# Final rotation evacuation and output stores regrouped across engines, with per-trip helper dispatch unrolled into branches

A Trainium2 kernel in raw Bass, reviewed for correctness before it was run.

## The reference

~~~python
import numpy as np
import jax
import jax.numpy as jnp
def _softmax(x, axis=-1):
    return jax.nn.softmax(x, axis=axis)
def _gelu(x):
    return jax.nn.gelu(x, approximate=True)
def _silu(x):
    return jax.nn.silu(x)
def _sigmoid(x):
    return jax.nn.sigmoid(x)
def _layernorm(x, axis=-1, eps=1e-05):
    m = jnp.mean(x, axis=axis, keepdims=True)
    v = jnp.var(x, axis=axis, keepdims=True)
    return (x - m) / jnp.sqrt(v + eps)
def _scatter_add(tgt, idx, src, axis=0):
    return tgt.at[idx].add(src)
def _segment_sum(src, seg, n):
    return jax.ops.segment_sum(src, seg, n)
kernel_name = 'mk_cond_seq_d2_seqx_r8_fc58ea'
def setup_inputs(seed: int=0):
    np.random.seed(seed)
    _w = jnp.asarray
    def _rec_inputs():
        import jax
        import jax.numpy as jnp
        _rk = jax.random.key(seed)
        x = -0.0002928 + 1 * jax.random.normal(jax.random.fold_in(_rk, 1), (2, 512, 128), jnp.float32)
        _lenS = 512 - jax.random.randint(jax.random.fold_in(_rk, 7), (2,), 0, max(1, 512 // 4) + 1, jnp.int32)
        _lenS2 = 512 - jax.random.randint(jax.random.fold_in(_rk, 8), (2,), 0, max(1, 512 // 4) + 1, jnp.int32)
        itok_B_6_14 = jax.random.randint(jax.random.fold_in(_rk, 11), (2,), 6, 15, jnp.int32)
        condB_theta = jax.random.uniform(jax.random.fold_in(_rk, 12), (2,), jnp.float32, 0.0, 0.983423)
        condB_phi = jax.random.uniform(jax.random.fold_in(_rk, 13), (2,), jnp.float32, 0.0, 0.961312)
        return (x, itok_B_6_14, condB_theta, condB_phi)
    x, itok_B_6_14, condB_theta, condB_phi = _rec_inputs()
    def _L0_cond_setup():
        import jax, jax.numpy as jnp
        import numpy as np
        D = 128
        E = 8
        FF = 512
        TOPK = 2
        S = 32
        SE = 64
        SH = 128
        B, T = (2, 256)
        def _forward(x, subject_ids, ln_g, ln_b, subj_emb, hyp_w1, hyp_b1, hyp_w2, hyp_b2, sty_w1, sty_b1, sty_w2, sty_b2, router_w, exp_w1, exp_b1, exp_w2, exp_b2):
            mu = x.mean(-1, keepdims=True)
            var = x.var(-1, keepdims=True)
            h = (x - mu) * jax.lax.rsqrt(var + 1e-05) * ln_g + ln_b
            m_t = h.mean(1, keepdims=True)
            v_t = h.var(1, keepdims=True)
            h_norm = (h - m_t) * jax.lax.rsqrt(v_t + 1e-08)
            se = subj_emb[subject_ids]
            hyp = jax.nn.relu(se @ hyp_w1 + hyp_b1) @ hyp_w2 + hyp_b2
            sty = jax.nn.relu(hyp @ sty_w1 + sty_b1) @ sty_w2 + sty_b2
            gamma, beta = jnp.split(sty, 2, axis=-1)
            gamma = jax.nn.softplus(gamma) + 1e-08
            h = h_norm * gamma[:, None, :] + beta[:, None, :]
            h_flat = h.reshape(-1, D)
            probs = jax.nn.softmax(h_flat @ router_w, axis=-1)
            gates, idx = jax.lax.top_k(probs, TOPK)
            gates = gates / gates.sum(-1, keepdims=True)
            N = h_flat.shape[0]
            combine = jnp.zeros((N, E), h_flat.dtype).at[jnp.arange(N)[:, None], idx].add(gates)
            hid = jax.nn.relu(jnp.einsum('nd,edf->nef', h_flat, exp_w1) + exp_b1)
            eout = jnp.einsum('nef,efd->ned', hid, exp_w2) + exp_b2
            y = jnp.einsum('ned,ne->nd', eout, combine)
            return x + y.reshape(x.shape)
        key = jax.random.key(seed)
        ks = jax.random.split(key, 16)
        n = lambda k, sh, s=0.02: jax.random.normal(k, sh, dtype=jnp.float32) * s
        return {'x': jax.random.normal(ks[0], (B, T, D), dtype=jnp.float32), 'subject_ids': jax.random.randint(ks[1], (B,), 0, S), 'ln_g': jnp.ones((D,), jnp.float32), 'ln_b': jnp.zeros((D,), jnp.float32), 'subj_emb': n(ks[2], (S, SE)), 'hyp_w1': n(ks[3], (SE, SH), 1.0 / np.sqrt(SE)), 'hyp_b1': jnp.zeros((SH,), jnp.float32), 'hyp_w2': n(ks[4], (SH, SH), 1.0 / np.sqrt(SH)), 'hyp_b2': jnp.zeros((SH,), jnp.float32), 'sty_w1': n(ks[5], (SH, SH // 2), 1.0 / np.sqrt(SH)), 'sty_b1': jnp.zeros((SH // 2,), jnp.float32), 'sty_w2': n(ks[6], (SH // 2, 2 * D), 1.0 / np.sqrt(SH // 2)), 'sty_b2': jnp.zeros((2 * D,), jnp.float32), 'router_w': n(ks[7], (D, E), 1.0 / np.sqrt(D)), 'exp_w1': n(ks[8], (E, D, FF), 1.0 / np.sqrt(D)), 'exp_b1': jnp.zeros((E, FF), jnp.float32), 'exp_w2': n(ks[9], (E, FF, D), 1.0 / np.sqrt(FF)), 'exp_b2': jnp.zeros((E, D), jnp.float32)}
    _L0_cond_all = _L0_cond_setup()
    _L0_cond_in = {k: v for k, v in _L0_cond_all.items() if k in ('ln_g', 'ln_b', 'subj_emb', 'hyp_w1', 'hyp_b1', 'hyp_w2', 'hyp_b2', 'sty_w1', 'sty_b1', 'sty_w2', 'sty_b2', 'router_w', 'exp_w1', 'exp_b1', 'exp_w2', 'exp_b2')}
    del _L0_cond_all
    def _L1_cond_setup():
        import jax, jax.numpy as jnp
        import numpy as np
        key = jax.random.key(seed)
        k1, k2, k3 = jax.random.split(key, 3)
        B, N, D = (16, 512, 128)
        embeddings = jax.random.normal(k1, (B, N, D), dtype=jnp.float32)
        theta = jax.random.uniform(k2, (B,), dtype=jnp.float32)
        phi = jax.random.uniform(k3, (B,), dtype=jnp.float32)
        return {'embeddings': embeddings, 'theta': theta, 'phi': phi}
    _L1_cond_all = _L1_cond_setup()
    _L1_cond_in = {k: v for k, v in _L1_cond_all.items() if k in ()}
    del _L1_cond_all
    return {'x': x, 'itok_B_6_14': itok_B_6_14, 'condB_theta': condB_theta, 'condB_phi': condB_phi, 'L0_cond_ln_g': _L0_cond_in['ln_g'], 'L0_cond_ln_b': _L0_cond_in['ln_b'], 'L0_cond_subj_emb': _L0_cond_in['subj_emb'], 'L0_cond_hyp_w1': _L0_cond_in['hyp_w1'], 'L0_cond_hyp_b1': _L0_cond_in['hyp_b1'], 'L0_cond_hyp_w2': _L0_cond_in['hyp_w2'], 'L0_cond_hyp_b2': _L0_cond_in['hyp_b2'], 'L0_cond_sty_w1': _L0_cond_in['sty_w1'], 'L0_cond_sty_b1': _L0_cond_in['sty_b1'], 'L0_cond_sty_w2': _L0_cond_in['sty_w2'], 'L0_cond_sty_b2': _L0_cond_in['sty_b2'], 'L0_cond_router_w': _L0_cond_in['router_w'], 'L0_cond_exp_w1': _L0_cond_in['exp_w1'], 'L0_cond_exp_b1': _L0_cond_in['exp_b1'], 'L0_cond_exp_w2': _L0_cond_in['exp_w2'], 'L0_cond_exp_b2': _L0_cond_in['exp_b2']}
def reference(x, itok_B_6_14, condB_theta, condB_phi, L0_cond_ln_g, L0_cond_ln_b, L0_cond_subj_emb, L0_cond_hyp_w1, L0_cond_hyp_b1, L0_cond_hyp_w2, L0_cond_hyp_b2, L0_cond_sty_w1, L0_cond_sty_b1, L0_cond_sty_w2, L0_cond_sty_b2, L0_cond_router_w, L0_cond_exp_w1, L0_cond_exp_b1, L0_cond_exp_w2, L0_cond_exp_b2):
    import jax
    import jax.numpy as jnp
    def _L0_cond_ref(x, subject_ids, ln_g, ln_b, subj_emb, hyp_w1, hyp_b1, hyp_w2, hyp_b2, sty_w1, sty_b1, sty_w2, sty_b2, router_w, exp_w1, exp_b1, exp_w2, exp_b2):
        import jax, jax.numpy as jnp
        import numpy as np
        D = 128
        E = 8
        FF = 512
        TOPK = 2
        S = 32
        SE = 64
        SH = 128
        B, T = (2, 256)
        def _forward(x, subject_ids, ln_g, ln_b, subj_emb, hyp_w1, hyp_b1, hyp_w2, hyp_b2, sty_w1, sty_b1, sty_w2, sty_b2, router_w, exp_w1, exp_b1, exp_w2, exp_b2):
            mu = x.mean(-1, keepdims=True)
            var = x.var(-1, keepdims=True)
            h = (x - mu) * jax.lax.rsqrt(var + 1e-05) * ln_g + ln_b
            m_t = h.mean(1, keepdims=True)
            v_t = h.var(1, keepdims=True)
            h_norm = (h - m_t) * jax.lax.rsqrt(v_t + 1e-08)
            se = subj_emb[subject_ids]
            hyp = jax.nn.relu(se @ hyp_w1 + hyp_b1) @ hyp_w2 + hyp_b2
            sty = jax.nn.relu(hyp @ sty_w1 + sty_b1) @ sty_w2 + sty_b2
            gamma, beta = jnp.split(sty, 2, axis=-1)
            gamma = jax.nn.softplus(gamma) + 1e-08
            h = h_norm * gamma[:, None, :] + beta[:, None, :]
            h_flat = h.reshape(-1, D)
            probs = jax.nn.softmax(h_flat @ router_w, axis=-1)
            gates, idx = jax.lax.top_k(probs, TOPK)
            gates = gates / gates.sum(-1, keepdims=True)
            N = h_flat.shape[0]
            combine = jnp.zeros((N, E), h_flat.dtype).at[jnp.arange(N)[:, None], idx].add(gates)
            hid = jax.nn.relu(jnp.einsum('nd,edf->nef', h_flat, exp_w1) + exp_b1)
            eout = jnp.einsum('nef,efd->ned', hid, exp_w2) + exp_b2
            y = jnp.einsum('ned,ne->nd', eout, combine)
            return x + y.reshape(x.shape)
        return _forward(x, subject_ids, ln_g, ln_b, subj_emb, hyp_w1, hyp_b1, hyp_w2, hyp_b2, sty_w1, sty_b1, sty_w2, sty_b2, router_w, exp_w1, exp_b1, exp_w2, exp_b2)
    def _L1_cond_ref(embeddings, theta, phi):
        import jax, jax.numpy as jnp
        import numpy as np
        B, N, D = embeddings.shape
        e = embeddings.reshape(B, N, D // 4, 4)
        ct = jnp.cos(theta)[:, None, None]
        st = jnp.sin(theta)[:, None, None]
        cp = jnp.cos(phi)[:, None, None]
        sp = jnp.sin(phi)[:, None, None]
        x0, x1, x2, x3 = (e[..., 0], e[..., 1], e[..., 2], e[..., 3])
        out = jnp.stack([x0 * ct + x1 * st, -x0 * st + x1 * ct, x2 * cp + x3 * sp, -x2 * sp + x3 * cp], axis=-1)
        return out.reshape(B, N, D)
    x = _L0_cond_ref(x, itok_B_6_14, L0_cond_ln_g, L0_cond_ln_b, L0_cond_subj_emb, L0_cond_hyp_w1, L0_cond_hyp_b1, L0_cond_hyp_w2, L0_cond_hyp_b2, L0_cond_sty_w1, L0_cond_sty_b1, L0_cond_sty_w2, L0_cond_sty_b2, L0_cond_router_w, L0_cond_exp_w1, L0_cond_exp_b1, L0_cond_exp_w2, L0_cond_exp_b2)
    x = _L1_cond_ref(x, condB_theta, condB_phi)
    return x
_drawn_inputs = setup_inputs
def setup_inputs(seed=0):
    import zlib
    import numpy as np
    out = dict(_drawn_inputs(seed))
    spreads = {'L0_cond_ln_g': (1.0, 0.2),
     'L0_cond_ln_b': (0.0, 0.1),
     'L0_cond_hyp_b1': (0.0, 0.1),
     'L0_cond_hyp_b2': (0.0, 0.1),
     'L0_cond_sty_b1': (0.0, 0.1),
     'L0_cond_sty_b2': (0.0, 0.1),
     'L0_cond_exp_b1': (0.0, 0.1),
     'L0_cond_exp_b2': (0.0, 0.1)}
    factors = {}
    for name, (base, spread) in spreads.items():
        noise = np.random.default_rng([zlib.crc32(name.encode()), seed]).standard_normal(out[name].shape)
        drawn = base * np.exp(spread * noise) if base else spread * noise
        out[name] = jnp.asarray(drawn.astype(out[name].dtype))
    for name, factor in factors.items():
        out[name] = (out[name] * factor).astype(out[name].dtype)
    return out
~~~

## The kernel before

This version passed the check below.

Parts that the change does not touch are left out, as marked.

~~~python
import math
from contextlib import ExitStack
import concourse.bass as bass
from concourse import mybir
ALU = mybir.AluOpType
ACT = mybir.ActivationFunctionType
AX_X = mybir.AxisListType.X
F32 = mybir.dt.float32
F32R = mybir.dt.float32r
I32 = mybir.dt.int32
P = 128
B = 2
T = 512
TT = T // P
E = 8
FF = 512
FC = FF // P
S = 32
SE = 64
SH = 128
UE = B * FC
UP = 2 * UE
GP = 2 * B
PAIRS = E // 2
GROUPS = E * B
LEAD = 3
NZ = 4
NO = 4
NR = 2
NT = 4
DT = 3
SPLIT_AT = 4
WARM_UP = 7
LOGITS_AT = 6
ROUTE_AT = 4
EXP_AT = 5
COMBINE_T_AT = 12
SINES_AT = 0
FIRST_WEIGHED = {15: 0, 16: 1, 18: 2, 20: 3}
ACT_HIGHS = (5, 7, 9, 11)
POOL_LOWS = (2, 4, 6, 8)
DVE_FROM = 6
WEIGH_AT = 2
LN_EPS = 1e-5
TIME_EPS = 1e-8
GAMMA_EPS = 1e-8
ROUND = 1.5 * 2.0 ** 23
PI_BELOW = 3.1415925
TWO_PI_HIGH = 6.28125
TWO_PI_LOW = 2 * math.pi - TWO_PI_HIGH
PACK = {}
# ... lines 52 to 57 left out
PACK_FIRST = PACK["hyp_w2"][1]
PACK_COLS = max(s + c for _, s, c in PACK.values())
# ... lines 60 to 69 left out
def conditioned_experts_kernel(nc, x_tokens, x_features, subject_ids, theta, phi, params, exp_w, out):
    ctx = ExitStack()
    with ctx:
        def sb(name, shape, dtype=F32):
            return ctx.enter_context(nc.sbuf_tensor(name, shape, dtype))
        def sem(name):
            return ctx.enter_context(nc.semaphore(name))
# ... lines 77 to 112 left out
        LN, SEED, SQUARE, HALF_VAR, SQUARE_VAR, RSTD, SHIFT = range(7)
# ... lines 114 to 116 left out
        SCALE, BIAS, MEAN, WIDTH, OFFSET = range(7, 12)
# ... lines 118 to 143 left out
        combine_dram = nc.dram_tensor("combine_dram", (E, B * T), F32, kind="Internal").ap()
        z_ps = [ctx.enter_context(nc.psum_tensor(f"z_ps{i}", [P, T], F32)) for i in range(NZ)]
        o_ps = [ctx.enter_context(nc.psum_tensor(f"o_ps{i}", [P, T], F32)) for i in range(NO)]
# ... lines 147 to 200 left out
        z_ready = sem("z_ready")
        hid_ready = sem("hid_ready")
        hi_by_act = sem("hi_by_act")
        hi_by_dve = sem("hi_by_dve")
        lo_by_dve = sem("lo_by_dve")
        lo_by_pool = sem("lo_by_pool")
        unit_done = sem("unit_done")
        weighted_ready = sem("weighted_ready")
        y_added = sem("y_added")
        final_ready = sem("final_ready")
        out_by_act = sem("out_by_act")
        out_by_dve = sem("out_by_dve")
        b1_copied = sem("b1_copied")
        block = ctx.enter_context(nc.Block())
        HALF = T // 2
        @block.sync
        def _(sp):
            def load_x(b):
                sp.dma_start(x_tok[:, b * TT:(b + 1) * TT, :], x_tokens[:, b]).then_inc(x_loaded[b], 16)
            def load_w(e, loaded):
                sp.dma_start(w_raw[:, e, :], exp_w[e]).then_inc(loaded, 16)
            load_x(0)
            sp.dma_start(ids[:, :], subject_ids.rearrange("(o b) -> o b", o=1).to_broadcast([S, B]))\
                .then_inc(subject_loaded, 16)
            sp.dma_start(packed[:, 0:PACK_FIRST], params[:, 0:PACK_FIRST]).then_inc(params_loaded, 16)
            load_x(1)
            sp.dma_start(packed[:, PACK_FIRST:], params[:, PACK_FIRST:]).then_inc(params2_loaded, 16)
            load_w(0, w_first_loaded)
            load_w(1, w_second_loaded)
            sp.dma_start(y_sum[:, :, :], x_features).then_inc(y_init, 16)
            for e in range(2, E):
                load_w(e, w_rest_loaded)
            sp.wait_ge(combine_t_ready, 1)
            sp.dma_start(combine_dram.rearrange("e (j p) -> (e j) p", p=P), combine_t[:, :])\
                .then_inc(combine_stored, 16)
            sp.wait_ge(combine_stored, 16)
            def load_combine(e, tokens, loaded):
                sp.dma_start(combine_all[:, e, tokens],
                             combine_dram[e:e + 1, tokens].to_broadcast([P, tokens.stop - tokens.start]))\
                    .then_inc(loaded, 16)
            load_combine(0, slice(0, T), cb_loaded[0])
            load_combine(1, slice(0, T), cb_loaded[1])
            load_combine(0, slice(T, B * T), cb_loaded[2])
            load_combine(1, slice(T, B * T), cb_loaded[3])
            for e in range(2, E):
                load_combine(e, slice(0, B * T), cb_second_pair_loaded if e < 4 else cb_rest_loaded)
            for b in range(B):
                sp.wait_ge(out_by_act, b + 1)
                sp.dma_start(out[:, b, 0:HALF], out_sb[:, b, 0:HALF]).then_inc(out_stored, 16)
            sp.wait_ge(out_stored, 2 * B * 16)
        @block.gpsimd
        def _(pool):
            nc.gpsimd.iota(part[:, 0:1], [[0, 1]], base=0, channel_multiplier=1).then_inc(consts_ready, 1)
            nc.gpsimd.memset(ident[:, :], 0.0).then_inc(consts_ready, 1)
            pool.wait_ge(consts_ready, 2)
            nc.gpsimd.affine_select(out=ident[:, :], in_=ident[:, :], compare_op=ALU.not_equal, fill=1.0,
                                    base=0, pattern=[[-1, P]], channel_multiplier=1).then_inc(consts_ready, 1)
            nc.gpsimd.tensor_copy(part_f[:, 0:1], part[:, 0:1]).then_inc(consts_ready, 1)
            nc.gpsimd.memset(eps[:, 0:1], LN_EPS).then_inc(eps_ready, 1)
            nc.gpsimd.memset(eps[:, 1:2], TIME_EPS).then_inc(eps_ready, 1)
            pool.wait_ge(subject_loaded, 16)
            nc.gpsimd.tensor_scalar(ids_f[:, 0:B], ids[:, :], 0.0, float(S), ALU.is_lt, ALU.mult)\
# ... lines 263 to 265 left out
            pool.wait_ge(onehot_step, 2)
            nc.gpsimd.tensor_tensor(ids_f[:, 2 * B:3 * B], ids_f[:, 0:B], ids_f[:, B:2 * B], ALU.add)\
                .then_inc(onehot_step, 1)
            pool.wait_ge(onehot_step, 3)
            pool.wait_ge(consts_ready, 4)
            nc.gpsimd.tensor_scalar(onehot[:, :], ids_f[:, 2 * B:3 * B], part_f[0:S, 0:1], None, ALU.is_equal)\
                .then_inc(onehot_step, 1)
            for n, a in enumerate((theta, phi)):
                pool.dma_start(angles[:, n, :], a.rearrange("(o b) -> o b", o=1).to_broadcast([P, B]))\
                    .then_inc(angles_loaded, 16)
# ... lines 276 to 279 left out
            for m in (above, below):
                nc.gpsimd.memset(m[:, :], 0.0).then_inc(consts_ready, 1)
            for n, (m, base) in enumerate(((above, 1), (below, -1))):
                pool.wait_ge(consts_ready, 6 + n)
                nc.gpsimd.affine_select(out=m[:, :], in_=m[:, :], compare_op=ALU.not_equal, fill=1.0,
                                        base=base, pattern=[[-1, P]], channel_multiplier=1)\
                    .then_inc(consts_ready, 1)
            def split_low(i, k, half, first=False, by_pool=False):
                cols = slice(half * FF, (half + 1) * FF)
                if by_pool:
                    pool.wait_ge(w_hi_by_pool, half + 1)
                elif first:
                    pool.wait_ge(w_hi_ready, half + 1)
                else:
                    pool.wait_ge(w_hi_ready, 4 * i + 2 * k + half - 1)
                nc.gpsimd.tensor_tensor(w_lo[k % 2][:, cols], w_raw[:, 2 * i + k, cols],
                                        w_hi[k % 2][:, cols].bitcast(F32), ALU.subtract)\
                    .then_inc(w_lo_ready, 1)
            done = [0]
# ... lines 299 to 302 left out
            def sine_arguments():
# ... lines 304 to 307 left out
                settle(ts(ang[:, 1, :], angles[:, 1, :], part_f[:, 1:2], None, ALU.mult))
                settle(tt(ang[:, 2, :], ang[:, 0, :], ang[:, 1, :], ALU.add))
                settle(ts(ang[:, 3, :], ang[:, 2, :], 1 / (2 * math.pi), ROUND, ALU.mult, ALU.add))
                settle(ts(ang[:, 4, :], ang[:, 3, :], -ROUND, None, ALU.add))
                settle(ts(ang[:, 5, :], ang[:, 4, :], -TWO_PI_HIGH, None, ALU.mult))
                settle(tt(ang[:, 6, :], ang[:, 2, :], ang[:, 5, :], ALU.add))
                settle(ts(ang[:, 5, :], ang[:, 4, :], -TWO_PI_LOW, None, ALU.mult))
                settle(tt(ang[:, 7, :], ang[:, 6, :], ang[:, 5, :], ALU.add))
                settle(ts(ang[:, 8, :], ang[:, 7, :], PI_BELOW, -PI_BELOW, ALU.min, ALU.max))
                settle(ts(ang[:, 7, :], ang[:, 8, :], 0.0, 2.0, ALU.max, ALU.mult))
                settle(tt(ang[:, 6, :], ang[:, 7, :], ang[:, 8, :], ALU.subtract))
                ts(ang[:, 9, :], ang[:, 6, :], -1.0, math.pi / 2, ALU.mult, ALU.add).then_inc(angles_ready, 1)
            def rotation(b):
                tt, ts = nc.gpsimd.tensor_tensor, nc.gpsimd.tensor_scalar
                pool.wait_ge(sines_ready, 2)
                settle(ts(ang[:, 0, :], ang[:, 10, :], part_f[:, 3:4], None, ALU.mult))
                settle(tt(ang[:, 1, :], ang[:, 0, :], ang[:, 10, :], ALU.subtract))
                for n, (m, c) in enumerate(((ident, 11), (below, 0), (above, 1))):
                    settle(ts(rot_t[:, n, :], m[:, :], ang[:, c, b:b + 1], None, ALU.mult))
                settle(tt(rot_t[:, 0, :], rot_t[:, 0, :], rot_t[:, 1, :], ALU.add))
                tt(rot[:, b, :], rot_t[:, 0, :], rot_t[:, 2, :], ALU.add).then_inc(rot_ready, 1)
                pool.wait_ge(rot_ready, b + 1)
            def add_group(i, q, first=False):
                pool.wait_ge(weighted_ready, GP * i + q + 1)
                b = q // 2 if first else q % B
                if first and q % 2 == 0:
                    pool.wait_ge(y_init, 16)
                elif first:
                    pool.wait_ge(y_added, q)
                else:
                    pool.wait_ge(y_added, GP * i + q - B + 1)
                nc.gpsimd.tensor_tensor(y_sum[:, b, :], y_sum[:, b, :], weighted[q % NT][:, :], ALU.add)\
                    .then_inc(y_added, 1)
            def copy_high(half):
                cols = slice(half * FF, (half + 1) * FF)
                nc.gpsimd.tensor_copy(w_hi[1][:, cols], w_raw[:, 1, cols]).then_inc(w_hi_by_pool, 1)
            split_low(0, 0, 0, first=True)
            pool.wait_ge(w_second_loaded, 16)
# ... lines 346 to 350 left out
            for k in POOL_LOWS:
                pool.wait_ge(hid_ready, k + 1)
                if k >= NZ:
                    pool.wait_ge(unit_done, k - NZ + 1)
                nc.gpsimd.tensor_tensor(hid_lo[k % NZ][:, :], hid[k % NR][:, :],
                                        hid_hi[k % NZ][:, :].bitcast(F32), ALU.subtract).then_inc(lo_by_pool, 1)
# ... lines 357 to 369 left out
                split_low(i, 2, 1)
                add_group(i, 2)
            rotation(0)
            split_low(PAIRS - 1, 1, 0)
            add_group(PAIRS - 1, -1)
            split_low(PAIRS - 1, 1, 1)
            rotation(1)
            for q in range(GP - 1):
                add_group(PAIRS - 1, q)
        @block.scalar
        def _(act):
            nc.scalar.preload_act_table_set("natural_log_exp_and_others")
            act.wait_ge(eps_ready, 2)
            def seed(b):
                act.wait_ge(tok_mean_var, TT * (b + 1))
                nc.scalar.activation(tok_s[:, b, LN, :], mean_var[:, b * TT:(b + 1) * TT, 1], ACT.Ln,
                                     bias=eps[:, 0:1]).then_inc(tok_seed, 1)
                act.wait_ge(tok_seed, 2 * b + 1)
                nc.scalar.activation(tok_s[:, b, SEED, :], tok_s[:, b, LN, :], ACT.Exp, scale=-0.5)\
                    .then_inc(tok_seed, 1)
            def normalise_rest(b):
                act.wait_ge(tok_rstd, 2 * (b + 1))
                for t in range(DT, TT):
                    nc.scalar.activation(xn_tok[:, b * TT + t, :], x_tok[:, b * TT + t, :], ACT.Identity,
                                         scale=tok_s[:, b, RSTD, t:t + 1], bias=tok_s[:, b, SHIFT, t:t + 1])\
                        .then_inc(xn_by_act, 1)
            def time_ln(b):
                act.wait_ge(t_mean_var, b + 1)
                nc.scalar.activation(t_s[:, b, LN:LN + 1], t_mv[:, b, 1:2], ACT.Ln, scale=g_squared[:, 0:1],
                                     bias=eps[:, 1:2]).then_inc(t_seed, 1)
            def time_exp(b):
                act.wait_ge(t_seed, 2 * b + 1)
                nc.scalar.activation(t_s[:, b, SEED:SEED + 1], t_s[:, b, LN:LN + 1], ACT.Exp, scale=-0.5)\
                    .then_inc(t_seed, 1)
            def h_high(b):
                act.wait_ge(affine_ready, 2 * (b + 1))
                nc.scalar.activation(h_hi[:, b, :], xn_t[b][:, :], ACT.Identity,
                                     scale=t_s[:, b, SCALE:SCALE + 1], bias=t_s[:, b, BIAS:BIAS + 1])\
                    .then_inc(h_hi_ready, 1)
            def h_float(b):
                act.wait_ge(affine_ready, 2 * (b + 1))
                nc.scalar.activation(h_all[:, b, :], xn_t[b][:, :], ACT.Identity,
                                     scale=t_s[:, b, SCALE:SCALE + 1], bias=t_s[:, b, BIAS:BIAS + 1])\
                    .then_inc(h_ready, 1)
            def split_high(i, k, half):
                cols = slice(half * FF, (half + 1) * FF)
                nc.scalar.activation(w_hi[k % 2][:, cols], w_raw[:, 2 * i + k, cols], ACT.Copy)\
                    .then_inc(w_hi_ready, 1)
            act.wait_ge(subject_mm, 1)
            nc.scalar.copy(emb_t[:, :], small_ps[0:SE, 0:B]).then_inc(subject_act, 1)
            seed(0)
            act.wait_ge(subject_mm, 2)
            nc.scalar.activation(hyp_1[:, :], small_ps[:, 2:2 + B], ACT.Relu, bias=param("hyp_b1"))\
                .then_inc(subject_act, 1)
            normalise_rest(0)
            act.wait_ge(subject_mm, 3)
            nc.scalar.activation(hyp_2[:, :], small_ps[:, 4:4 + B], ACT.Identity, bias=param("hyp_b2"))\
                .then_inc(subject_act, 1)
            act.wait_ge(subject_mm, 4)
            nc.scalar.activation(sty_1[:, :], small_ps[0:SH // 2, 6:6 + B], ACT.Relu, bias=param("sty_b1"))\
                .then_inc(subject_act, 1)
            seed(1)
            act.wait_ge(w_first_loaded, 16)
            split_high(0, 0, 0)
            act.wait_ge(subject_mm, 5)
            graw, braw = small_ps[:, 8:8 + B], small_ps[:, 10:10 + B]
            gamma_b, beta_b = param("sty_b2")[:, 0:1], param("sty_b2")[:, 1:2]
            nc.scalar.activation(soft[:, 0:B], graw, ACT.Abs, bias=gamma_b).then_inc(soft_step, 1)
            nc.scalar.activation(soft[:, 3 * B:4 * B], graw, ACT.Relu, bias=gamma_b).then_inc(soft_step, 1)
            act.wait_ge(soft_step, 1)
            nc.scalar.activation(soft[:, B:2 * B], soft[:, 0:B], ACT.Exp, scale=-1.0).then_inc(soft_step, 1)
            act.wait_ge(g_ready, 1)
            time_ln(0)
            act.wait_ge(soft_step, 3)
            nc.scalar.activation(soft[:, 2 * B:3 * B], soft[:, B:2 * B], ACT.Ln, bias=1.0).then_inc(soft_step, 1)
            time_exp(0)
            nc.scalar.activation(beta[:, :], braw, ACT.Identity, bias=beta_b).then_inc(soft_step, 1)
            def copy_b1(i, k):
                nc.scalar.copy(b1_now[k % 2][:, :], b1_cols[:, bass.ds((2 * i + k) * FC, FC)])\
                    .then_inc(b1_copied, 1)
            def hidden(i, k, first):
                u = UP * i + k
                parity, _, c = unit_parts(k, first)
                bias = b1_now[parity][:, c:c + 1]
                act.wait_ge(z_ready, u + 1)
                if k % 2 == 0 or first and k in ACT_HIGHS:
                    if not (first and k < NZ):
                        act.wait_ge(unit_done, u - NZ + 1)
                    nc.scalar.activation(hid_hi[k % NZ][:, :], z_ps[k % NZ][:, :], ACT.Relu, bias=bias)\
                        .then_inc(hi_by_act, 1)
                if first and k - NR in POOL_LOWS:
                    act.wait_ge(lo_by_pool, POOL_LOWS.index(k - NR) + 1)
                elif not first or k >= NR:
                    act.wait_ge(lo_by_dve, lows_by_dve(i, k - NR, first))
                nc.scalar.activation(hid[k % NR][:, :], z_ps[k % NZ][:, :], ACT.Relu, bias=bias)\
                    .then_inc(hid_ready, 1)
            split_high(0, 0, 1)
            h_high(0)
            h_float(0)
            normalise_rest(1)
            copy_b1(0, 0)
            copy_b1(0, 1)
            def exponentials():
                act.wait_ge(shifted_ready, 1)
                nc.scalar.activation(e_prob[:, :, :], shifted[:, :, :], ACT.Exp).then_inc(e_prob_ready, 1)
            def combine_columns():
                act.wait_ge(combine_t_ps, 1)
                nc.scalar.copy(combine_t[:, :], combine_ps[0:E * B * TT, 0:P]).then_inc(combine_t_ready, 1)
            def sines():
                act.wait_ge(angles_ready, 1)
                nc.scalar.activation(ang[:, 10, :], ang[:, 8, :], ACT.Sin).then_inc(sines_ready, 1)
                nc.scalar.activation(ang[:, 11, :], ang[:, 9, :], ACT.Sin).then_inc(sines_ready, 1)
            def first_split(k):
                if k == UP - FC:
                    act.wait_ge(w_rest_loaded, (E - 2) * 16)
                    act.wait_ge(hid_ready, UP - FC)
                    copy_b1(0, 2)
                    split_high(0, 2, 0)
                if k == UP - 1:
                    act.wait_ge(unit_done, UP - FC)
                    split_high(0, 2, 1)
            def pair(i, last=False):
                for k in range(UP):
                    if k % UE == 0:
                        act.wait_ge(b1_copied, 2 * i + k // UE + 1)
                    hidden(i, k, first=False)
                    if last and k == SINES_AT:
                        sines()
                    half = k % UE - SPLIT_AT
                    if half in (0, 1) and not (last and k >= UE):
                        if half == 0:
                            copy_b1(i, k // UE + 1)
                        split_high(i, k // UE + 1, half)
            def time_seed():
                time_ln(1)
                time_exp(1)
            first_extra = {1: time_seed, 3: lambda: h_float(1), 4: lambda: h_high(1), EXP_AT: exponentials,
                           COMBINE_T_AT: combine_columns}
            for k in range(UP):
                if k in (0, FC):
                    act.wait_ge(b1_copied, k // FC + 1)
                hidden(0, k, first=True)
                if k in first_extra:
                    first_extra[k]()
                first_split(k)
            with act.Fori(1, PAIRS - 1) as i:
                pair(i)
            pair(PAIRS - 1, last=True)
            for b in range(B):
                act.wait_ge(final_ready, 2 * b + 1)
                nc.scalar.copy(out_sb[:, b, 0:HALF], final_ps[b][0][:, 0:HALF]).then_inc(out_by_act, 1)
            for b in range(B):
                act.wait_ge(out_by_dve, b + 1)
                act.dma_start(out[:, b, HALF:T], out_sb[:, b, HALF:T]).then_inc(out_stored, 16)
        @block.vector
        def _(dve):
            done = [0]
            def step(ins):
                done[0] += 1
                ins.then_inc(dve_step, 1)
                return done[0]
            def settle(ins):
                dve.wait_ge(dve_step, step(ins))
            def token_stats(b, tiles):
                dve.wait_ge(x_loaded[b], 16)
                for t in tiles:
                    n = step(nc.vector.bn_stats(stats[:, b * TT + t, :], x_tok[:, b * TT + t, :]))
                return n - len(tiles)
            def token_variances(b, n):
# ... lines 539 to 543 left out
                step(nc.vector.tensor_scalar(s[:, HALF_VAR, :], mean_var[:, b * TT:(b + 1) * TT, 1], -0.5,
                                             -LN_EPS / 2, ALU.mult, ALU.add))
            def token_rstd(b):
                s = tok_s[:, b]
# ... lines 548 to 550 left out
                nc.vector.scalar_tensor_tensor(s[:, RSTD, :], s[:, SQUARE_VAR, :], 1.5, s[:, SEED, :],
                                               ALU.add, ALU.mult).then_inc(tok_rstd, 1)
                dve.wait_ge(tok_rstd, 2 * b + 1)
                nc.vector.scalar_tensor_tensor(s[:, SHIFT, :], mean_var[:, b * TT:(b + 1) * TT, 0], -1.0,
# ... lines 555 to 560 left out
            def time_stats(b):
# ... lines 562 to 566 left out
                step(nc.vector.tensor_scalar(s[:, HALF_VAR:HALF_VAR + 1], t_mv[:, b, 1:2], g_squared[:, 1:2],
                                             -TIME_EPS / 2, ALU.mult, ALU.add))
                settle(nc.vector.tensor_scalar(s[:, SQUARE:SQUARE + 1], t_mv[:, b, 0:1], ln_g, ln_b,
                                               ALU.mult, ALU.add))
                settle(nc.vector.tensor_scalar(s[:, MEAN:MEAN + 1], s[:, SQUARE:SQUARE + 1], ln_b, -1.0,
                                               ALU.subtract, ALU.mult))
            def affine(b):
# ... lines 574 to 582 left out
                dve.wait_ge(dve_step, n)
                settle(nc.vector.tensor_scalar(col(RSTD), col(SQUARE_VAR), 1.5, col(SEED), ALU.add, ALU.mult))
                nc.vector.tensor_scalar(col(SCALE), col(RSTD), col(WIDTH), None, ALU.mult).then_inc(affine_ready, 1)
                dve.wait_ge(soft_step, 5)
                nc.vector.tensor_scalar(col(BIAS), col(RSTD), col(OFFSET), beta[:, b:b + 1], ALU.mult, ALU.add)\
                    .then_inc(affine_ready, 1)
            def feature_masks():
# ... lines 590 to 595 left out
                dve.wait_ge(dve_step, n)
                nc.vector.tensor_scalar(part_f[:, 2:3], part_f[:, 1:2], -1.0, 1.0, ALU.mult, ALU.add)\
                    .then_inc(masks_ready, 1)
            def split_h(b):
# ... lines 600 to 605 left out
            token_stats(1, range(2))
            token_rstd(0)
            normalise(0)
            n = token_stats(1, range(2, TT))
            token_variances(1, n - 2)
            dve.wait_ge(params_loaded, 16)
            settle(nc.vector.tensor_tensor(g_squared[:, 0:1], ln_g, ln_g, ALU.mult))
            nc.vector.tensor_scalar(g_squared[:, 1:2], g_squared[:, 0:1], -0.5, None, ALU.mult).then_inc(g_ready, 1)
            dve.wait_ge(g_ready, 1)
            time_stats(0)
            dve.wait_ge(soft_step, 4)
            step(nc.vector.scalar_tensor_tensor(gamma[:, :], soft[:, 2 * B:3 * B], GAMMA_EPS,
                                                  soft[:, 3 * B:4 * B], ALU.add, ALU.add))
            affine(0)
            token_rstd(1)
            normalise(1)
            split_h(0)
            time_stats(1)
            def over(m):
                return red[:, m, :].unsqueeze(2).to_broadcast([P, B * TT, E])
            def reduce(m, src, op):
                settle(nc.vector.tensor_reduce(red[:, m, :], src[:, :, :], axis=AX_X, op=op))
            def tt(o, a, b_, op):
                settle(nc.vector.tensor_tensor(o[:, :, :], a[:, :, :], b_, op))
            def largest(m, src):
                reduce(m, src, ALU.max)
                tt(pick, src, over(m), ALU.is_equal)
                tt(pick, pick, rank[:, :, :], ALU.mult)
            def first_of(m, mask):
                reduce(m, pick, ALU.max)
                tt(mask, rank, over(m), ALU.is_equal)
            def route_1():
                dve.wait_ge(logits_ready, B)
                logits = logits_ps[:, 0:B * TT * E].rearrange("p (j e) -> p j e", e=E)
                settle(nc.vector.tensor_reduce(red[:, 0, :], logits, axis=AX_X, op=ALU.max))
                nc.vector.tensor_tensor(shifted[:, :, :], logits, over(0), ALU.subtract).then_inc(shifted_ready, 1)
            def route_2():
                dve.wait_ge(e_prob_ready, 1)
                reduce(1, e_prob, ALU.add)
                settle(nc.vector.reciprocal(red[:, 2, :], red[:, 1, :]))
                tt(prob, e_prob, over(2), ALU.mult)
            def route_3():
                dve.wait_ge(rank_ready, 1)
                largest(3, prob)
            def route_4():
                first_of(4, mask1)
                settle(nc.vector.scalar_tensor_tensor(rest[:, :, :], mask1[:, :, :], -2.0, prob[:, :, :],
                                                      ALU.mult, ALU.add))
            def route_5():
                largest(5, rest)
            def route_6():
                first_of(6, mask2)
                tt(mask1, mask1, mask2[:, :, :], ALU.add)
                tt(gates, prob, mask1[:, :, :], ALU.mult)
                reduce(7, gates, ALU.add)
                settle(nc.vector.reciprocal(red[:, 8, :], red[:, 7, :]))
                nc.vector.tensor_tensor(combine[:, :, :].rearrange("p e j -> p j e"), gates[:, :, :], over(8),
                                        ALU.mult).then_inc(combine_ready, 1)
            routing = dict(enumerate((route_1, route_2, route_3, route_4, route_5, route_6), ROUTE_AT))
            def split_unit(i, k, first):
                dve.wait_ge(hid_ready, UP * i + k + 1)
                if not (first and k < NZ):
                    dve.wait_ge(unit_done, UP * i + k - NZ + 1)
                if k % 2 == 1 and not (first and k in ACT_HIGHS):
                    nc.vector.tensor_copy(hid_hi[k % NZ][:, :], hid[k % NR][:, :]).then_inc(hi_by_dve, 1)
                    dve.wait_ge(hi_by_dve, highs_by_dve(i, k, first))
                nc.vector.tensor_tensor(hid_lo[k % NZ][:, :], hid[k % NR][:, :],
                                        hid_hi[k % NZ][:, :].bitcast(F32), ALU.subtract).then_inc(lo_by_dve, 1)
            def weigh_group(i, q, first=False):
                b, e = (q // 2, q % 2) if first else (q % B, 2 * i + q // B)
                dve.wait_ge(unit_done, UP * i + (q + 1) * FC)
                if not (first and q < NT):
                    dve.wait_ge(y_added, GP * i + q - NT + 1)
                nc.vector.scalar_tensor_tensor(weighted[q % NT][:, :], o_ps[q % NO][:, :],
                                               b2_cols[:, bass.ds(e, 1)],
                                               combine_all[:, e, b * T:(b + 1) * T], ALU.add, ALU.mult)\
                    .then_inc(weighted_ready, 1)
            for k in range(UP + DVE_FROM):
                if k not in POOL_LOWS:
                    split_unit(0, k, first=True)
                if k == 1:
                    affine(1)
                if k in routing:
                    routing[k]()
                if k == FC:
                    split_h(1)
                if k == UP - FC:
                    feature_masks()
                if k in FIRST_WEIGHED:
                    dve.wait_ge(cb_loaded[FIRST_WEIGHED[k]], 16)
                    weigh_group(0, FIRST_WEIGHED[k], first=True)
            dve.wait_ge(cb_second_pair_loaded, 2 * 16)
            with dve.Fori(1, PAIRS - 1) as i:
                for k in range(DVE_FROM, UP + DVE_FROM):
                    split_unit(i, k, first=False)
                    if k % FC == WEIGH_AT:
                        weigh_group(i, k // FC - 1)
                    if k == UP:
                        dve.wait_ge(cb_rest_loaded, (E - 4) * 16)
            for k in range(DVE_FROM, UP):
                split_unit(PAIRS - 1, k, first=False)
                if k % FC == WEIGH_AT:
                    weigh_group(PAIRS - 1, k // FC - 1)
            dve.wait_ge(unit_done, E * UE)
            for half in range(2):
                cols = slice(half * HALF, (half + 1) * HALF)
                nc.vector.scalar_tensor_tensor(weighted[-1][:, cols], o_ps[-1][:, cols], b2_cols[:, E - 1:E],
                                               combine_all[:, E - 1, (B - 1) * T + half * HALF:(B - 1) * T + (half + 1) * HALF],
                                               ALU.add, ALU.mult).then_inc(weighted_ready, 1)
            for b in range(B):
                dve.wait_ge(final_ready, 2 * b + 2)
                nc.vector.tensor_copy(out_sb[:, b, HALF:T], final_ps[b][1][:, 0:HALF]).then_inc(out_by_dve, 1)
        @block.tensor
        def _(pe):
            def mm(o, l, r, start=True, stop=True):
                return nc.tensor.matmul(o, l, r, start=start, stop=stop)
            def transposed(o, i, n=P):
                return nc.tensor.transpose(o, i, ident[0:n, 0:n])
            def keep_warm(n, cols=P):
                for _ in range(n):
                    mm(z_ps[3][:, 0:cols], ident[:, :], ident[:, 0:cols])
            def transpose_tokens(b, tiles=range(TT)):
                for t in tiles:
                    if t < DT:
# ... lines 730 to 751 left out
            def high_passes(i, k, first=False):
# ... lines 753 to 755 left out
                if not (first and k < NZ):
                    pe.wait_ge(hid_ready, UP * i + k - NZ + 1)
                elif k == 2:
                    pe.wait_ge(soft_step, 5)
                if first and k in (0, UE):
                    pe.wait_ge(h_hi_ready, b + 1)
                z = z_ps[k % NZ][:, :]
                cols = slice(c * P, (c + 1) * P)
                mm(z, w_hi[parity][:, cols], h_hi[:, b, :], True, False)
                mm(z, w_lo[parity][:, cols], h_hi[:, b, :], False, False)
            def low_pass(k, first=False):
                parity, b, c = unit_parts(k, first)
# ... lines 768 to 771 left out
            def second_product(i, k, first=False):
                parity, _, c = unit_parts(k % UP, first)
                if k in ((0, FC) if first else (0, UE)):
                    pe.wait_ge(w_lo_ready, 4 * i + 2 * parity + 2)
                if c == 0:
                    if not first:
                        pe.wait_ge(weighted_ready, GP * i + k // FC - NO + 1)
                    elif k < 2 * FC:
                        pe.wait_ge(h_ready, k // FC + 1)
                        pe.wait_ge(h_hi_ready, k // FC + 1)
# ... lines 782 to 795 left out
                else:
                    pe.wait_ge(lo_by_dve, lows_by_dve(i, k, first))
                mm(o, w_hi[parity][:, cols], hid_lo[k % NZ][:, :], False, c == FC - 1).then_inc(unit_done, 1)
            def logits(b):
                if b == 0:
# ... lines 801 to 829 left out
            with pe.Fori(1, PAIRS) as i:
                for k in range(UP):
                    high_passes(i, k)
                    low_pass(k)
                    second_product(i, k - LEAD)
            def final_sum(b, half, stop):
                return mm(final_ps[b][half][:, 0:HALF], rot[:, b, :], y_sum[:, b, half * HALF:(half + 1) * HALF],
                          True, stop)
            for k in range(-LEAD, -1):
                second_product(PAIRS, k)
            pe.wait_ge(hid_ready, E * UE - 2)
            pe.wait_ge(rot_ready, B)
            pe.wait_ge(y_added, GROUPS - 2)
# ... lines 843 to 846 left out
            for half in range(2):
                final_sum(0, half, True).then_inc(final_ready, 1)
            for half in range(2):
                pe.wait_ge(weighted_ready, GROUPS + half)
                mm(final_ps[1][half][:, 0:HALF], rot[:, 1, :], weighted[-1][:, half * HALF:(half + 1) * HALF],
                   False, True).then_inc(final_ready, 1)
def kernel(**inputs):
    import numpy as np
# ... lines 855 to 881 left out
    args = [nc.dram_tensor(k, v.shape, mybir.dt.from_np(v.dtype), kind="ExternalInput").ap()
            for k, v in arrays.items()]
    out = nc.dram_tensor("out_dram", (P, B, T), F32, kind="ExternalOutput").ap()
# ... lines 885 to 888 left out
~~~

## The change

The change regroups the last stage so that batch 0 leaves in a single store. ScalarE copies three of the four final PSUM halves, VectorE copies only the last one, the sync queue stores batch 0 whole and the first half of batch 1, and the scalar queue stores the rest. The rest is tidying: the dictionaries that scheduled extra work in the first pair become explicit branches, the routing steps get descriptive names, and the last group's combine weights get a named slice. Apart from the tail, the instruction order on each engine is meant to stay the same.

~~~diff
--- before.py
+++ after.py
@@ -243,12 +243,13 @@
             load_combine(0, slice(T, B * T), cb_loaded[2])
             load_combine(1, slice(T, B * T), cb_loaded[3])
             for e in range(2, E):
                 load_combine(e, slice(0, B * T), cb_second_pair_loaded if e < 4 else cb_rest_loaded)
-            for b in range(B):
-                sp.wait_ge(out_by_act, b + 1)
-                sp.dma_start(out[:, b, 0:HALF], out_sb[:, b, 0:HALF]).then_inc(out_stored, 16)
-            sp.wait_ge(out_stored, 2 * B * 16)
+            sp.wait_ge(out_by_act, 2)
+            sp.dma_start(out[:, 0], out_sb[:, 0]).then_inc(out_stored, 16)
+            sp.wait_ge(out_by_act, 3)
+            sp.dma_start(out[:, 1, 0:HALF], out_sb[:, 1, 0:HALF]).then_inc(out_stored, 16)
+            sp.wait_ge(out_stored, 3 * 16)
         @block.gpsimd
         def _(pool):
             nc.gpsimd.iota(part[:, 0:1], [[0, 1]], base=0, channel_multiplier=1).then_inc(consts_ready, 1)
             nc.gpsimd.memset(ident[:, :], 0.0).then_inc(consts_ready, 1)
@@ -378,9 +379,8 @@
                 add_group(PAIRS - 1, q)
         @block.scalar
         def _(act):
             nc.scalar.preload_act_table_set("natural_log_exp_and_others")
-            act.wait_ge(eps_ready, 2)
             def seed(b):
                 act.wait_ge(tok_mean_var, TT * (b + 1))
                 nc.scalar.activation(tok_s[:, b, LN, :], mean_var[:, b * TT:(b + 1) * TT, 1], ACT.Ln,
                                      bias=eps[:, 0:1]).then_inc(tok_seed, 1)
@@ -414,8 +414,9 @@
             def split_high(i, k, half):
                 cols = slice(half * FF, (half + 1) * FF)
                 nc.scalar.activation(w_hi[k % 2][:, cols], w_raw[:, 2 * i + k, cols], ACT.Copy)\
                     .then_inc(w_hi_ready, 1)
+            act.wait_ge(eps_ready, 2)
             act.wait_ge(subject_mm, 1)
             nc.scalar.copy(emb_t[:, :], small_ps[0:SE, 0:B]).then_inc(subject_act, 1)
             seed(0)
             act.wait_ge(subject_mm, 2)
@@ -478,17 +479,8 @@
             def sines():
                 act.wait_ge(angles_ready, 1)
                 nc.scalar.activation(ang[:, 10, :], ang[:, 8, :], ACT.Sin).then_inc(sines_ready, 1)
                 nc.scalar.activation(ang[:, 11, :], ang[:, 9, :], ACT.Sin).then_inc(sines_ready, 1)
-            def first_split(k):
-                if k == UP - FC:
-                    act.wait_ge(w_rest_loaded, (E - 2) * 16)
-                    act.wait_ge(hid_ready, UP - FC)
-                    copy_b1(0, 2)
-                    split_high(0, 2, 0)
-                if k == UP - 1:
-                    act.wait_ge(unit_done, UP - FC)
-                    split_high(0, 2, 1)
             def pair(i, last=False):
                 for k in range(UP):
                     if k % UE == 0:
                         act.wait_ge(b1_copied, 2 * i + k // UE + 1)
@@ -499,29 +491,40 @@
                     if half in (0, 1) and not (last and k >= UE):
                         if half == 0:
                             copy_b1(i, k // UE + 1)
                         split_high(i, k // UE + 1, half)
-            def time_seed():
-                time_ln(1)
-                time_exp(1)
-            first_extra = {1: time_seed, 3: lambda: h_float(1), 4: lambda: h_high(1), EXP_AT: exponentials,
-                           COMBINE_T_AT: combine_columns}
             for k in range(UP):
                 if k in (0, FC):
                     act.wait_ge(b1_copied, k // FC + 1)
                 hidden(0, k, first=True)
-                if k in first_extra:
-                    first_extra[k]()
-                first_split(k)
+                if k == 1:
+                    time_ln(1)
+                    time_exp(1)
+                elif k == 3:
+                    h_float(1)
+                elif k == 4:
+                    h_high(1)
+                elif k == EXP_AT:
+                    exponentials()
+                elif k == COMBINE_T_AT:
+                    combine_columns()
+                if k == UP - FC:
+                    act.wait_ge(w_rest_loaded, (E - 2) * 16)
+                    act.wait_ge(hid_ready, UP - FC)
+                    copy_b1(0, 2)
+                    split_high(0, 2, 0)
+                elif k == UP - 1:
+                    act.wait_ge(unit_done, UP - FC)
+                    split_high(0, 2, 1)
             with act.Fori(1, PAIRS - 1) as i:
                 pair(i)
             pair(PAIRS - 1, last=True)
-            for b in range(B):
-                act.wait_ge(final_ready, 2 * b + 1)
-                nc.scalar.copy(out_sb[:, b, 0:HALF], final_ps[b][0][:, 0:HALF]).then_inc(out_by_act, 1)
-            for b in range(B):
-                act.wait_ge(out_by_dve, b + 1)
-                act.dma_start(out[:, b, HALF:T], out_sb[:, b, HALF:T]).then_inc(out_stored, 16)
+            for n, (b, half) in enumerate(((0, 0), (0, 1), (1, 0))):
+                act.wait_ge(final_ready, n + 1)
+                nc.scalar.copy(out_sb[:, b, half * HALF:(half + 1) * HALF], final_ps[b][half][:, 0:HALF])\
+                    .then_inc(out_by_act, 1)
+            act.wait_ge(out_by_dve, 1)
+            act.dma_start(out[:, 1, HALF:T], out_sb[:, 1, HALF:T]).then_inc(out_stored, 16)
         @block.vector
         def _(dve):
             done = [0]
             def step(ins):
@@ -614,9 +617,9 @@
             dve.wait_ge(g_ready, 1)
             time_stats(0)
             dve.wait_ge(soft_step, 4)
             step(nc.vector.scalar_tensor_tensor(gamma[:, :], soft[:, 2 * B:3 * B], GAMMA_EPS,
-                                                  soft[:, 3 * B:4 * B], ALU.add, ALU.add))
+                                                soft[:, 3 * B:4 * B], ALU.add, ALU.add))
             affine(0)
             token_rstd(1)
             normalise(1)
             split_h(0)
@@ -633,36 +636,35 @@
                 tt(pick, pick, rank[:, :, :], ALU.mult)
             def first_of(m, mask):
                 reduce(m, pick, ALU.max)
                 tt(mask, rank, over(m), ALU.is_equal)
-            def route_1():
+            def shift_logits():
                 dve.wait_ge(logits_ready, B)
                 logits = logits_ps[:, 0:B * TT * E].rearrange("p (j e) -> p j e", e=E)
                 settle(nc.vector.tensor_reduce(red[:, 0, :], logits, axis=AX_X, op=ALU.max))
                 nc.vector.tensor_tensor(shifted[:, :, :], logits, over(0), ALU.subtract).then_inc(shifted_ready, 1)
-            def route_2():
+            def probabilities():
                 dve.wait_ge(e_prob_ready, 1)
                 reduce(1, e_prob, ALU.add)
                 settle(nc.vector.reciprocal(red[:, 2, :], red[:, 1, :]))
                 tt(prob, e_prob, over(2), ALU.mult)
-            def route_3():
+            def first_choice_ranks():
                 dve.wait_ge(rank_ready, 1)
                 largest(3, prob)
-            def route_4():
+            def first_choice():
                 first_of(4, mask1)
                 settle(nc.vector.scalar_tensor_tensor(rest[:, :, :], mask1[:, :, :], -2.0, prob[:, :, :],
                                                       ALU.mult, ALU.add))
-            def route_5():
+            def second_choice_ranks():
                 largest(5, rest)
-            def route_6():
+            def combine_weights():
                 first_of(6, mask2)
                 tt(mask1, mask1, mask2[:, :, :], ALU.add)
                 tt(gates, prob, mask1[:, :, :], ALU.mult)
                 reduce(7, gates, ALU.add)
                 settle(nc.vector.reciprocal(red[:, 8, :], red[:, 7, :]))
                 nc.vector.tensor_tensor(combine[:, :, :].rearrange("p e j -> p j e"), gates[:, :, :], over(8),
                                         ALU.mult).then_inc(combine_ready, 1)
-            routing = dict(enumerate((route_1, route_2, route_3, route_4, route_5, route_6), ROUTE_AT))
             def split_unit(i, k, first):
                 dve.wait_ge(hid_ready, UP * i + k + 1)
                 if not (first and k < NZ):
                     dve.wait_ge(unit_done, UP * i + k - NZ + 1)
@@ -684,12 +686,21 @@
                 if k not in POOL_LOWS:
                     split_unit(0, k, first=True)
                 if k == 1:
                     affine(1)
-                if k in routing:
-                    routing[k]()
-                if k == FC:
+                if k == ROUTE_AT:
+                    shift_logits()
                     split_h(1)
+                elif k == ROUTE_AT + 1:
+                    probabilities()
+                elif k == ROUTE_AT + 2:
+                    first_choice_ranks()
+                elif k == ROUTE_AT + 3:
+                    first_choice()
+                elif k == ROUTE_AT + 4:
+                    second_choice_ranks()
+                elif k == ROUTE_AT + 5:
+                    combine_weights()
                 if k == UP - FC:
                     feature_masks()
                 if k in FIRST_WEIGHED:
                     dve.wait_ge(cb_loaded[FIRST_WEIGHED[k]], 16)
@@ -706,16 +717,16 @@
                 split_unit(PAIRS - 1, k, first=False)
                 if k % FC == WEIGH_AT:
                     weigh_group(PAIRS - 1, k // FC - 1)
             dve.wait_ge(unit_done, E * UE)
+            last_weights = combine_all[:, E - 1, (B - 1) * T:B * T]
             for half in range(2):
                 cols = slice(half * HALF, (half + 1) * HALF)
                 nc.vector.scalar_tensor_tensor(weighted[-1][:, cols], o_ps[-1][:, cols], b2_cols[:, E - 1:E],
-                                               combine_all[:, E - 1, (B - 1) * T + half * HALF:(B - 1) * T + (half + 1) * HALF],
-                                               ALU.add, ALU.mult).then_inc(weighted_ready, 1)
-            for b in range(B):
-                dve.wait_ge(final_ready, 2 * b + 2)
-                nc.vector.tensor_copy(out_sb[:, b, HALF:T], final_ps[b][1][:, 0:HALF]).then_inc(out_by_dve, 1)
+                                               last_weights[:, cols], ALU.add, ALU.mult)\
+                    .then_inc(weighted_ready, 1)
+            dve.wait_ge(final_ready, 4)
+            nc.vector.tensor_copy(out_sb[:, 1, HALF:T], final_ps[1][1][:, 0:HALF]).then_inc(out_by_dve, 1)
         @block.tensor
         def _(pe):
             def mm(o, l, r, start=True, stop=True):
                 return nc.tensor.matmul(o, l, r, start=start, stop=stop)
~~~

## The check

The check is the build for the chip, then a run in the instruction-level simulator with its race detector on. The run must end, and the outputs must be finite and agree with the reference within bounds. The ways it can end:

A. it passes
B. a data race: two accesses to the same memory (SBUF, PSUM or DRAM) that nothing orders, a PSUM bank conflict among them
C. a semaphore race: a wait that different increments can meet, or an increment or clear that is not ordered with a wait and can change what the wait sees
D. deadlock or hang: instructions wait on each other for ever, whether the build finds the cycle, the simulator stops, or the run times out
E. NaN or inf turns up in an output or on the way
F. wrong values: finite, but they differ from the reference by more than the check allows
G. a read of memory that was never written or still holds another tile's data, or an access out of bounds
H. the build refuses the kernel: no space, an operand or instruction that the hardware rules do not allow, or a check of the builder such as low-precision accumulation
I. the chip stops the program with an error

## The review, before the run

**Output tail, the only part with new synchronisation.** PE raises `final_ready` four times: two from `final_sum(0, half, True)`, then two from the accumulating matmuls into `final_ps[1][half]`. The order is (0,0), (0,1), (1,0), (1,1). ScalarE's list `((0, 0), (0, 1), (1, 0))` waits for 1, 2 and 3, so each copy waits for its own matmul. VectorE waits for 4 and reads `final_ps[1][1]`. All four halves are copied exactly once.

**`out_by_act`.** Only ScalarE raises it, three times in order. At 2, both halves of `out_sb[:, 0]` are written, which is what `sp.dma_start(out[:, 0], out_sb[:, 0])` reads. At 3, `out_sb[:, 1, 0:HALF]` is written.

**`out_by_dve`.** It rises once. `act.wait_ge(out_by_dve, 1)` guards the store of `out_sb[:, 1, HALF:T]`, the only region VectorE now writes.

**`out_stored`.** There are two sync stores and one scalar store at 16 each, giving 48. The only wait is `3 * 16`, the full total, so no partial mix of completions can satisfy it. The three DRAM destinations are disjoint and cover `out`.

**PSUM banks.** The new reader pairing is ScalarE on `final_ps[0][1]`. Meanwhile PE may write `final_ps[1][*]` and VectorE may read `o_ps[-1]`.
- Before the change, VectorE's read of `final_ps[0][1]` was equally unordered against PE's writes to `final_ps[1][*]`. A shared bank would already have been a conflict.
- PE's write of `final_ps[0][1]` has no visible ordering against VectorE's last read of `o_ps[-1]`. An overlap there would also have failed before.
- The simultaneous reads of `final_ps[1][0]` by ScalarE and `final_ps[1][1]` by VectorE existed before.
- The `z_ps` and `o_ps` tiles are `[P, T]` fp32, 2 KiB, one bank each. The definition of `final_ps` is not shown but is unchanged.

**Deadlock.** ScalarE's wait for 3 needs `weighted_ready >= GROUPS` = 16. VectorE supplies 15 whole groups and then two half groups, reaching 17, without waiting for any ScalarE tail copy. PE does not wait on the output copies. VectorE's final wait for 4 needs `weighted_ready` 17, which it raised earlier. There is no cycle.

**ScalarE first pair.** UP = 16 and FC = 4. The old table had keys 1, 3, 4, 5 and 12, which are distinct, so an `elif` chain is equivalent. At k = 12 both `combine_columns()` and the weight split must run, in that order. The split sits in a separate `if k == UP - FC`, so neither is lost. The k = 15 branch is the old one. Counts of `b1_copied`, `w_hi_ready` and `hid_ready` are unchanged.

**VectorE first pair.** ROUTE_AT and FC are both 4. The old code ran `route_1` and then `split_h(1)` at k = 4; the new branch runs `shift_logits()` and then `split_h(1)`. The other five steps stay at k = 5 to 9. `affine(1)` at 1 and `feature_masks()` at 12 remain outside the chain. The `dve_step` sequence is identical.

**`eps_ready`.** The wait moves past function definitions only, which emit nothing. It still precedes `seed(0)`, the first reader of `eps`.

**Slices.** `last_weights` has 512 columns starting at `(B-1)*T`. `last_weights[:, cols]` with 0:256 and 256:512 gives the old ranges. Slicing a view again already occurs with `s = tok_s[:, b]`. `out[:, 0]` and `out_sb[:, 0]` are both [128, 512] fp32, so the store needs no cast.

**Numerics.** ScalarE already copied fp32 PSUM halves in this tail. Moving one more half there changes no arithmetic.

**Least trust.** The ScalarE copy of `final_ps[0][1]` deserves the least trust, because the declarations of `final_ps` and `out_sb` are not shown. An alias of the second half of `out_sb[:, 0]` with a buffer VectorE still reads could race with that copy. Nothing visible suggests one.

Chances: A 95%, B 2%, C 0.5%, D 0.5%, E 0.2%, F 0.8%, G 0.3%, H 0.6%, I 0.1%.

Forecast: A

## The result

The version passed the check.

## Which parts matter

Each of these was run through the same check:

- the change without its part at lines 247 to 382 (from `for b in range(B):`) of the kernel before: failed with a data race ("RaceCondition: Single-core race (core 0) / WRITE(out_sb) without proper synchronization with prior op READ(out_sb) that updates out_stored to 32, but this WRITE only waited on out_stored >= 0. The prior op is SDMA packets on HWDGE queue of SP (qSPDynamicHW) engines 0,1,2,3,4,5,6,7,8,9,10,11,12,13,14,15 (#26 on engine 0). / Prior Instruction I-82 :  SP DMACopy wait:S[out_by_act]>=2 out=[dt.float32@out_dram_set+512:[[1024, 128], [1, 256]]] in=[dt.float32@out_sb_set+512:[[1024, 128], [1, 256]]] queue=qSPDynamicHW mode=Copy oob_is_err=True cce_op=AluOpType.b")

## Why

The risk sits in the output tail. There the same semaphore, `out_by_act`, now counts something different. Before the change its second increment meant that batch 1's first half was copied. Now ScalarE runs `for n, (b, half) in enumerate(((0, 0), (0, 1), (1, 0))):`, so the second increment means that batch 0's second half is copied, and the third stands for batch 1's first half.

The sync queue was rewritten to match. `sp.wait_ge(out_by_act, 2)` precedes the store of `out_sb[:, 0]`, both of whose halves ScalarE has written by then. `sp.wait_ge(out_by_act, 3)` precedes the store of `out_sb[:, 1, 0:HALF]`. The fourth region has one writer and one reader: VectorE's copy raises `out_by_dve`, and `act.wait_ge(out_by_dve, 1)` stands before the scalar queue's store.

The run with the part at lines 247 to 382 left out decides this. It kept the old sync loop beside the new ScalarE loop, and it failed with a race on `out_sb`. The named reader is the SP copy with `wait:S[out_by_act]>=2` and input offset 512. With T = 512 that offset is batch 1, first half. At a count of 2 that region's copy, ScalarE's third, is not ordered before the store, so the store can read while ScalarE writes. The spans of the omitted part also touch the `eps_ready` wait, but the message names the store.

That hybrid held two more faults that its report does not reach (not run). The old loop ends with `sp.wait_ge(out_stored, 2 * B * 16)`, which is 64. Two sync stores and one scalar store give 48, so the wait could never be met. Also, nothing would store batch 0's second half. In the full change the wait is `3 * 16`, the exact total of three stores.

On the PSUM side each copy waits for its own matmul. PE raises `final_ready` in the order (0,0), (0,1), (1,0), (1,1). ScalarE waits for `n + 1` and VectorE for 4. Keeping ScalarE's old waits of `2 * b + 1` would have let a copy start before its matmul (not run).

The new reader of `final_ps[0][1]` is ScalarE. It can overlap PE's writes of `final_ps[1]` and VectorE's read of `final_ps[1][1]`. If these shared a bank, the old version would already have had VectorE's read of `final_ps[0][1]` unordered with PE's write there, and the old version passed.

The branches that replaced the dictionaries keep the order. At k = 12 both COMBINE_T_AT and `UP - FC` match. The weight split starts its own `if`, so both run. Had it been another `elif`, `copy_b1(0, 2)` would be lost. ScalarE's wait for `b1_copied` of 3 on entering the loop could then never be met, with only two copies issued before it (not run). On VectorE, `split_h(1)` moved from `k == FC` to `k == ROUTE_AT`; both are 4, so the sequence is the same.

The evidence does not settle where `final_ps` and `out_sb` are placed in memory, since their declarations are left out. The run with a part left out tests only the pairing of the sync stores with the ScalarE counts. The branch rewrites are supported by reading and by the pass as a whole.

## On a chip

The Trainium skill's page on PSUM says that two engines on one bank and quadrant at once raise an error on the chip, reads against reads included. The overlap of the ScalarE and VectorE final copies therefore rests on `final_ps` using separate banks, which only left-out lines show. No chip run or timing is shown, so whether the regrouped stores are faster is not known.

## The review in hindsight

The forecast was right. The deciding step was "At 2, both halves of `out_sb[:, 0]` are written", followed by "At 3, `out_sb[:, 1, 0:HALF]` is written". The run that kept the old sync loop raced on exactly that pairing. The `out_stored` total of 48 was also counted correctly.

One gap is real but harmless. The PSUM list omits ScalarE's read of `final_ps[0][1]` against VectorE's read of `final_ps[1][1]`, a pair that this change creates. The old unordered PE write of `final_ps[1][1]` closes it in the same way as the pairs that are listed.

The review gave "least trust" to the ScalarE copy of `final_ps[0][1]`, naming a possible alias of `out_sb`; the check reported no fault from one. The run with a part left out tested a different point, the meaning of each `out_by_act` value.

## What to carry to other kernels

When a producer's loop over a counting semaphore is reordered or lengthened, write down what each count now stands for and recheck every waiter against that list. An unchanged wait can still be met while it guards the wrong bytes, as the run with the old store loop showed by racing. When stores are merged, recount the completion total at 16 per DMA and wait for the full sum.
